# A change to a kernel

A Trainium2 kernel in raw Bass. Each change is traced through the code before it is run; then its result is given, and at the end why.

## The inputs

From the reference program:

~~~python
kernel_name = 'mk_macaron_d2_jaxref_r8_44bf91'
~~~

The reference program's inputs, by name, type and shape:

~~~text
L0_attn_x: float32 [8, 512, 128]
L0_attn_qkv_w: float32 [384, 128]
L0_attn_proj_w: float32 [128, 128]
L0_attn_alpha_log: float32 [16]
L0_attn_beta_log: float32 [16]
L0_ffn_router_w: float32 [8, 128]
L0_ffn_w1_all: float32 [8, 128, 128]
L0_ffn_w2_all: float32 [8, 128, 128]
L1_attn_in_proj_weight: float32 [384, 128]
L1_attn_in_proj_bias: float32 [384]
L1_attn_out_proj_weight: float32 [128, 128]
L1_attn_out_proj_bias: float32 [128]
L1_ffn_w_gate: float32 [352, 128]
L1_ffn_w_up: float32 [352, 128]
L1_ffn_w_down: float32 [128, 352]
~~~

## The kernel

This version passes the check below. Parts that the changes do not touch are left out, as marked.

~~~python
import concourse.bass as bass
import concourse.mybir as mybir
from contextlib import ExitStack
F32 = mybir.dt.float32
U32 = mybir.dt.uint32
ACT = mybir.ActivationFunctionType
ALU = mybir.AluOpType
AX = mybir.AxisListType.X
P = 128
B, T, C = 8, 512, 128
TPB = T // P
NT = B * TPB
GROUPS = B
E = 8
H, HD = 16, 8
CH = 32
NCH = P // CH
HQ = CH // HD
# ... lines 19 to 25 left out
ATT_EPS = 1e-6
# ... lines 27 to 33 left out
class Chain:
# ... lines 35 to 38 left out
    def add(self, ins):
# ... lines 40 to 44 left out
    def settle(self):
        self.need(self.k)
# ... lines 47 to 49 left out
def macaron(nc, x, qkv_w, proj_w, alpha_log, beta_log, router_w, w1, w2,
            in_w, in_b, out_w, out_b, w_gate, w_up, w_down, out):
    with ExitStack() as ctx:
# ... lines 53 to 64 left out
        pos = sb("pos", [P, T])
# ... lines 66 to 86 left out
        xnT = sb("xnT", [P, 8 * P])
# ... lines 88 to 100 left out
        phi_q = sb("phi_q", [P, T])
        phi_k = sb("phi_k", [P, T])
# ... lines 103 to 128 left out
        relu_q = work(0, T)
        hq = sb("hq", [P, TPB, FK])
        hqT = sb("hqT", [P, 2, 3, P])
        ps = ctx.enter_context(nc.psum_tensor("ps", [P, 8, 512], F32))
        def bank(k, *dims):
            n = 1
            for d in dims:
                n *= d
            v = ps[:, k, 0:n]
            if len(dims) == 2:
                v = v.rearrange("p (a b) -> p a b", a=dims[0])
            if len(dims) == 3:
                v = v.rearrange("p (a b c) -> p a b c", a=dims[0], b=dims[1])
            return v
# ... lines 143 to 145 left out
        s_rT_done, s_rT, s_wT_done, s_wT, s_sp, s_tie = [sem(n) for n in ("s_rT_done", "s_rT", "s_wT_done", "s_wT", "s_sp", "s_tie")]
        s_head, s_par = sem("s_head"), sem("s_par")
        s_prep_pe, s_prep_act, s_prep_dve = sem("s_prep_pe"), sem("s_prep_act"), sem("s_prep_dve")
# ... lines 149 to 168 left out
        S = {ph: {n: sem(f"{ph}_{n}") for n in NAMES + MORE[ph.split("_")[0]]} for ph in PHASES}
        wqkvT, projT, inT, woT = wT[:, 0:3, :], wT[:, 3, :], wT[:, 4:7, :], wT[:, 7, :]
        def tile_b(i, j):
# ... lines 172 to 203 left out
        def known_after(i, n):
            return type(i) is int and i >= n
# ... lines 206 to 214 left out
        def _(sp_q):
# ... lines 216 to 231 left out
            sp_q.dma_start(out_b_all[:, :], out_b.rearrange("(a f) -> a f", a=1).to_broadcast([P, C])).then_inc(s_par, 16)
# ... lines 233 to 247 left out
        def _(pool):
            prep = Chain(pool, s_prep_pool)
# ... lines 250 to 260 left out
            def ln_group(s, i, n):
                pool.wait_ge(s["var_ready"], i + 1)
                pool.sem_inc(s_passed, 1)
                nc.gpsimd.tensor_scalar(vareps[:, 0:n], meanvar[:, 0:n, 1], LN_EPS, None,
                                        ALU.add).then_inc(s["pool_chain"], 1)
                nc.gpsimd.tensor_scalar(negmean[:, 0:n], meanvar[:, 0:n, 0], -1.0, None,
                                        ALU.mult).then_inc(s["pool_chain"], 1)
# ... lines 268 to 271 left out
                nc.gpsimd.tensor_tensor(shift[:, 0:n], negmean[:, 0:n], rstd[:, 0:n],
                                        ALU.mult).then_inc(s["rstd_ready"], 1)
# ... lines 274 to 300 left out
            def linatt_prefix(s, i, side):
                st = state[:, side, :, :, :].rearrange("p j c f -> p (j c) f")
                pool.wait_ge(s["state_taken"], HQ * i + HQ)
                for k in range(1, TPB * NCH - 1):
                    nc.gpsimd.tensor_tensor(st[:, k, :], st[:, k, :], st[:, k - 1, :],
                                            ALU.add).then_inc(s["prefix_ready"], 1)
                    pool.wait_ge(s["prefix_ready"], i * (TPB * NCH - 2) + k)
            def slot_pairs(s, i, first=0, last=B):
                for b in range(first, last):
                    pool.wait_ge(s["pv_ready"], B * i + b + 1)
                    nc.gpsimd.tensor_tensor(prod[:, b, 0:B // 2, :], prod[:, b, 0:B // 2, :], prod[:, b, B // 2:B, :],
                                            ALU.add).then_inc(s["pair_ready"], 1)
            class FfnPool:
# ... lines 314 to 320 left out
                def layer_norm(self, g):
# ... lines 322 to 326 left out
                    nc.gpsimd.tensor_tensor(shift[:, 0:TPB], negmean[:, 0:TPB], rstd[:, 0:TPB],
                                            ALU.mult).then_inc(s["rstd_ready"], 1)
                def x_divide(self, g):
# ... lines 330 to 333 left out
                    nc.gpsimd.tensor_tensor(self.vb, self.rows, self.per_block(fq_x[4]), ALU.mult).then_inc(s["x_divided"], 1)
                def h_late(self, g):
                    pool.wait_ge(self.s["hq_ready"], g + 1)
                    nc.gpsimd.tensor_tensor(hq_blocks(EARLY, TPB - EARLY), by_block(fq_h[0], EARLY, TPB - EARLY),
                                            late(h_max[:, g % 2, :]), ALU.mult).then_inc(self.s["hq_late"], 1)
                def x_back(self, g):
# ... lines 340 to 344 left out
                    nc.gpsimd.tensor_tensor(self.quantized, self.vb, self.per_block(fq_x[3]), ALU.mult).then_inc(s["xq_ready"], 1)
# ... lines 346 to 404 left out
        def _(act):
# ... lines 406 to 418 left out
            def attention_weights_out(part):
                act.wait_ge(s_wT_done, part + 1)
                if part == 0:
                    nc.scalar.activation(wT[:, 0:4, :], bank(1, 4, P), ACT.Copy).then_inc(s_wT, 1)
                else:
                    nc.scalar.activation(wT[:, 4:7, :].rearrange("p a (h d) -> p a h d", d=HD),
                                         bank(1, 3 * P).rearrange("p (h a d) -> p a h d", a=3, d=HD), ACT.Copy)
                    nc.scalar.activation(wT[:, 7, :], bank(1, 4, P)[:, 3, :], ACT.Copy).then_inc(s_wT, 1)
            def heads_out():
                act.wait_ge(s_const, 1)
                nc.scalar.activation(headcols[:, H:2 * H], blockdiag[:, :].rearrange("p (h d) -> p h d", d=HD)[:, :, 0],
                                     ACT.Copy).then_inc(s_prep_act, 1)
            def fp4_weight_out(m):
# ... lines 432 to 438 left out
                a.then_inc(s_prep_act, 1)
# ... lines 440 to 445 left out
            def normalise(s, i, n, tile, begin=0, into=0, full=TPB):
                act.wait_ge(s["rstd_ready"], i + 1)
                for j in range(begin, n):
                    a = nc.scalar.activation(xn[:, into + j, :], tile(i, j), ACT.Identity,
                                             scale=rstd[:, j:j + 1], bias=shift[:, j:j + 1])
                if n != full // 2:
                    a.then_inc(s["xn_ready"], 1)
# ... lines 453 to 458 stand in the diff
                    nc.scalar.activation(exs[:, :, :], ex[:, :, :], ACT.Exp).then_inc(s["exp_ready"], 1)
                def body(i, more, side):
                    for e in range(E):
                        act.wait_ge(s["up_done"], i * E + e + 1)
                        nc.scalar.activation(relu_h[:, e % 2, :], bank(2 + e % 2, T), ACT.Relu).then_inc(s["relu_done"], 1)
                        act.wait_ge(s["relu_done"], i * E + e + 1)
                        act.wait_ge(s["down_done"], i * E + e + 1)
                        nc.scalar.activation(sq_h[:, e % 2, :], relu_h[:, e % 2, :], ACT.Square).then_inc(s["sq_ready"], 1)
                        if e == 2 and (first or type(i) is not int or i > 0):
                            gate_exp(i)
# ... lines 469 to 485 stand in the diff
                                x_offsets(nxt, 0)
                            if e == 5:
                                normalise(nxt, 1, TPB // 2, tile_n)
                            if e == 6:
                                normalise(nxt, 1, TPB, tile_n, TPB // 2)
                            if e == 7:
                                evac_xnT(nxt, 0)
                        if not first and known_after(i, GROUPS - 2) and more:
                            if e == 0:
                                heads_out()
                            if e in (1, 2):
# ... lines 497 to 510 stand in the diff
                else:
                    gate_exp(0)
# ... lines 513 to 521 left out
                body(GROUPS - 1, False, 1)
            def linatt(s, nxt):
                def ahead(i):
# ... lines 525 to 532 stand in the diff
                    nc.scalar.activation(k_tok[:, :, :], bank(3, TPB, C), ACT.Copy).then_inc(s["ktok_ready"], 1)
                    act.wait_ge(s["phiq_ready"], i + 1)
                    for hh in range(HQ):
                        nc.scalar.activation(q_bd[:, side, hh, :], phi_q[:, :], ACT.Copy,
                                             scale=headsel[:, hh:hh + 1]).then_inc(s["qbd_ready"], 1)
                def take_states(i, side):
                    act.wait_ge(s["state_done"], i + 1)
                    for g in range(HQ):
# ... lines 541 to 544 left out
                def body(i, side):
                    if not known_below(i, GROUPS - 1):
                        return
                    if known_below(i, GROUPS - 2):
                        ahead(i + 2)
                    else:
                        act.wait_ge(s["tr_done"], GROUPS)
                        normalise(nxt, 0, TPB, tile_b)
                    front(i + 1, 1 - side)
                    take_states(i + 1, 1 - side)
                    if known_below(i, GROUPS - 2):
# ... lines 556 to 562 stand in the diff
                evac_xnT(s, 1)
                linatt_bodies(act, body)
            def normal(s, first, g):
# ... lines 566 to 571 left out
                a.then_inc(s["xn_ready"], 1)
# ... lines 573 to 577 left out
            class AttFront:
                def __init__(self, s):
                    self.s = s
                def xnT_half(self, i, k):
                    act.wait_ge(self.s["tr_done"], 2 * i + k + 1)
                    nc.scalar.activation(xnT[:, T * k:T * k + T], bank(k, T), ACT.Copy).then_inc(self.s["xnT_ready"], 1)
                def take(self, i, n, dst, a):
                    act.wait_ge(self.s["lin_done"], 6 * i + n + 1)
                    half = dst[:, 4 * (n % 2):4 * (n % 2) + 4, :]
                    if a is None:
# ... lines 588 to 601 left out
            def att(s, front, nxt):
                def exp_half(i, k):
                    act.wait_ge(s["sub_ready"], 2 * i + k + 1)
# ... lines 605 to 610 left out
                def x_out(i, k):
                    act.wait_ge(s["proj_done"], 2 * i + k + 1)
                    act.sem_inc(s_passed, 1)
                    nc.scalar.activation(slots_t(i, 4 * k, 4), bank(k, 4, C), ACT.Copy).then_inc(s["out_free"], 1)
                def ahead(i):
                    act.wait_ge(s["tr_done"], 2 * i)
                    normalise(s, i, B, tile_t)
# ... lines 618 to 658 left out
            def ffn(s, first, front):
# ... lines 660 to 662 left out
                def x_out(g):
                    act.wait_ge(s["down_done"], g * TPB + TPB)
                    nc.scalar.activation(group_f(first, g), bank(7, TPB, C), ACT.Copy).then_inc(s["x_done"], 1)
# ... lines 666 to 713 left out
            moe(S["moe_a"], S["linatt"], tile_b, True)
# ... lines 715 to 721 left out
        def _(dve):
            prep = Chain(dve, s_prep_dve)
            def blocks(a):
                return a.rearrange("p (k w) -> p k w", w=BLK)
            class Fp4:
# ... lines 727 to 753 left out
                def divide(self):
                    self.ch.need(self.t)
                    nc.vector.tensor_tensor(blocks(self.v), self.src3, self.wide(self.rs),
                                            ALU.mult).then_inc(self.divided, 1)
# ... lines 758 to 764 left out
                def rescale(self):
                    self.ch.need(self.t)
                    nc.vector.tensor_tensor(self.dst3, blocks(self.v), self.wide(self.sl), ALU.mult).then_inc(self.last, 1)
            w4 = Fp4(prep, fq_h, fraw[:, :], blocks(fraw[:, :]), blocks(fraw[:, :]), s_fv, s_fm, 1, s_fq)
            def denominator_base():
# ... lines 770 to 773 left out
                prep.link(nc.vector.tensor_tensor(sp[:, 4, :], sp[:, 3, :], sp[:, 2, :], ALU.add))
                prep.link(nc.vector.tensor_scalar(sp[:, 5, :], sp[:, 4, :], 1e-6, None, ALU.add))
                prep.link(nc.vector.tensor_tensor(sp[:, 6, 0:1], sp[:, 5, 0:1], sp[:, 5, 1:2], ALU.mult))
                prep.link(nc.vector.tensor_scalar(sp[:, 7, 0:1], sp[:, 6, 0:1], float(HD) ** 0.5, None, ALU.mult))
                prep.link(nc.vector.tensor_scalar(pos[:, :], pos[:, :], sp[:, 7, 0:1], ATT_EPS, ALU.mult, ALU.max))
            def inverse_part(k):
                prep.add(nc.vector.reciprocal(pos[:, P * k:P * k + P], pos[:, P * k:P * k + P]))
            def ln_sums(ch, i, tiles, tile):
                for j in tiles:
                    ch.add(nc.vector.bn_stats(stats[:, j, :], tile(i, j)))
# ... lines 784 to 790 left out
            def ln_stats(s, ch, i, n, tile):
                ln_sums(ch, i, range(n), tile)
                ln_moments(s, ch, n)
            def x_scales(s, ch, g):
                dve.wait_ge(s["xn_ready"], g + 1)
# ... lines 796 to 799 left out
                    dve.wait_ge(s["xq_ready"], g)
                x4.nudged_scales()
                x4.inverse_out(s["x_inverse"])
# ... lines 803 to 808 stand in the diff
                    tb = tiebreak[:, :, :].rearrange("p a b -> p (a b)").unsqueeze(1).to_broadcast([P, TPB, E * E])
                    df = diff[:, :, :, :].rearrange("p j a b -> p j (a b)")
                    dve.wait_ge(s["logits_done"], i + 1)
                    copied = ch.add(nc.vector.tensor_copy(logits[:, :, :], bank(router_bank(first, i), TPB, E)))
                    between(0)
                    ch.need(copied)
                    ch.add(nc.vector.tensor_reduce(top[:, :], logits[:, :, :], AX, ALU.max))
                    for j in range(TPB):
                        l = logits[:, j, :]
                        compared = ch.add(nc.vector.tensor_tensor(diff[:, j, :, :], l.unsqueeze(1).to_broadcast([P, E, E]),
# ... lines 819 to 821 left out
                    nc.vector.tensor_tensor(ex[:, :, :], logits[:, :, :],
                                            top[:, :].unsqueeze(2).to_broadcast([P, TPB, E]),
                                            ALU.subtract).then_inc(s["sub_ready"], 1)
                    lifted = ch.add(nc.vector.scalar_tensor_tensor(df, df, TIE, tb, ALU.mult, ALU.add))
                    between(2)
                    ch.need(lifted)
                    ahead = ch.add(nc.vector.tensor_scalar(df, df, 0.0, None, ALU.is_gt))
                    between(3)
                    ch.need(ahead)
                    ch.link(nc.vector.tensor_reduce(rank[:, :, :], diff[:, :, :, :], AX, ALU.add))
                def gating_end(i):
                    dve.wait_ge(s["exp_ready"], i + 1)
                    ch.link(nc.vector.scalar_tensor_tensor(ex[:, :, :], rank[:, :, :], 2.0, exs[:, :, :],
                                                           ALU.is_lt, ALU.mult))
                    ch.link(nc.vector.tensor_reduce(den[:, :], ex[:, :, :], AX, ALU.add))
                    ch.link(nc.vector.reciprocal(den[:, :], den[:, :]))
                    ch.link(nc.vector.scalar_tensor_tensor(gates[:, :, :], ex[:, :, :], 0.5,
                                                           den[:, :].unsqueeze(2).to_broadcast([P, TPB, E]),
                                                           ALU.mult, ALU.mult))
                def body(i, more, ahead):
                    if not first and not more:
                        x_scales(nxt, ch, 0)
                    if first or type(i) is not int or i > 0:
                        gating_end(i)
                    def accumulate(e, j):
                        if j == 0:
                            dve.wait_ge(s["down_done"], i * E + e + 3)
                            dve.wait_ge(s["out_free"], i * E + e + 4)
                        t = nc.vector.scalar_tensor_tensor(tile_b(i, j), bank(4 + e % 4, TPB, C)[:, j, :],
                                                           gates[:, j, e:e + 1], tile_b(i, j), ALU.mult, ALU.add)
                        if j == TPB - 1:
                            t.then_inc(s["out_free"], 1)
                    for e in range(E):
                        if e == E - 1 and more:
                            gating(i + 1, lambda j: accumulate(E - 1, j))
# ... lines 857 to 871 stand in the diff
                                w4.divide()
                            if (i, e) == (0, 6):
                                w4.snap()
# ... lines 875 to 877 left out
                                w4.rescale()
                        if not more and not first:
                            if e == 0:
# ... lines 881 to 890 stand in the diff
                        dve.wait_ge(s_x0, 16)
                        ln_stats(s, ch, 0, TPB, tile_b)
                        dve.wait_ge(s_x1, 16)
                        dve.wait_ge(s["xn_ready"], 1)
                        ln_stats(s, ch, 1, TPB, tile_b)
# ... lines 896 to 911 left out
                    dve.wait_ge(s["out_free"], GROUPS * E + 4)
                return gating, gating_end, run
# ... lines 914 to 928 stand in the diff
                                            bank(2 + g, TPB * HQ, CH),
                                            causal[:, :].unsqueeze(1).to_broadcast([P, TPB * HQ, CH]),
                                            ALU.mult).then_inc(s["probs_ready"], 1)
                def pick(i, half, side):
                    dve.wait_ge(s["att_done"], 2 * i + half + 1)
                    both = ps[:, 6:8, :].rearrange("p c (j h n) -> p (c j) h n", j=TPB, h=HQ)
                    nc.vector.tensor_scalar(picked[:, :, :], both[:, :, 0, :], headsel[:, 0:1], None,
                                            ALU.mult).then_inc(s["pick_part"], 1)
                    for hh in range(1, HQ - 1):
                        dve.wait_ge(s["pick_part"], 6 * i + 3 * half + hh)
                        nc.vector.scalar_tensor_tensor(picked[:, :, :], both[:, :, hh, :], headsel[:, hh:hh + 1],
                                                       picked[:, :, :], ALU.mult, ALU.add).then_inc(s["pick_part"], 1)
                    dve.wait_ge(s["pick_part"], 6 * i + 3 * half + 3)
                    for a in range(2):
                        c = 2 * half + a
                        t = nc.vector.scalar_tensor_tensor(attT[:, side, :, CH * c:CH * c + CH],
                                                           bank(6 + a, TPB, HQ * CH)[:, :, CH * (HQ - 1):CH * HQ],
                                                           headsel[:, HQ - 1:HQ], picked[:, TPB * a:TPB * a + TPB, :],
                                                           ALU.mult, ALU.add)
                    t.then_inc(s["attT_ready"], 1)
                def residual(i):
                    dve.wait_ge(s["proj_done"], i + 1)
                    nc.vector.tensor_tensor(group_b(i), bank(1, TPB, C), group_b(i), ALU.add).then_inc(s["x_done"], 1)
# ... lines 952 to 962 stand in the diff
                        ln_stats(s, ch, i + 3, TPB, tile_b)
                        assert ch.k == PER["linatt"], ("linatt", ch.k)
                    elif i == GROUPS - 3:
                        ch.start(i * PER["linatt"] + pre)
                        dve.wait_ge(s["xn_ready"], GROUPS)
                        ln_stats(nxt, ch, 0, TPB, tile_b)
# ... lines 969 to 971 left out
                    if not (type(i) is int and i == 0):
# ... lines 973 to 976 left out
                    if not more:
                        gating_end(0)
                        dve.wait_ge(s_fw, 80)
# ... lines 980 to 987 stand in the diff
                scores(0, 1, 0)
                pre = ch.k
                linatt_bodies(dve, body)
                dve.wait_ge(nxt["xn_ready"], 1)
                ln_stats(nxt, ch, 1, TPB, tile_b)
                residual(GROUPS - 1)
                dve.wait_ge(s["x_done"], GROUPS)
            def att_sums(ch, i):
# ... lines 996 to 998 left out
                if i > 0:
                    dve.wait_ge(s["xn_ready"], i)
                ln_moments(s, ch, B)
            def att(s, nxt, ch, nxt_ch):
                def qk(i, b):
# ... lines 1004 to 1006 left out
                    nc.vector.tensor_tensor(prod[:, b, :, :], kT[:, :, :],
                                            qT[:, b, :].unsqueeze(1).to_broadcast([P, B, P]),
                                            ALU.mult).then_inc(s["qk_ready"], 1)
                def less_max(i, k):
# ... lines 1011 to 1014 left out
                    nc.vector.tensor_tensor(sc[:, 4 * k:4 * k + 4, :, :], scores,
                                            red[:, 4 * k:4 * k + 4, :].unsqueeze(2).to_broadcast([P, 4, B, H]),
                                            ALU.subtract).then_inc(s["sub_ready"], 1)
# ... lines 1018 to 1023 left out
                def pv(i, b):
# ... lines 1025 to 1027 left out
                    nc.vector.tensor_tensor(prod[:, b, :, :].rearrange("p a (h d) -> p a h d", h=H),
# ... lines 1029 to 1031 left out
                                            ALU.mult).then_inc(s["pv_ready"], 1)
                def body(i, more, ahead2):
                    less_max(i, 0)
                    if ahead2:
                        dve.wait_ge(s["xn_ready"], i + 2)
                        ln_stats(s, ch, i + 2, B, tile_t)
                    elif more:
                        dve.wait_ge(s["xn_ready"], TPB)
                        dve.wait_ge(s["out_free"], 3)
# ... lines 1041 to 1049 left out
                    if not more:
                        dve.wait_ge(s["out_free"], 4)
# ... lines 1052 to 1060 left out
                dve.sem_inc(s["out_free"], 2)
# ... lines 1062 to 1072 left out
            def ffn(s, first, ch, att_ch):
                v, m = fq_h[0], fq_h[1]
                h_inv = fq_h[4]
                def sums(g):
                    if not first:
                        i, k = order_f(False, g)
                        dve.wait_ge(S["att"]["out_free"], 2 * i + k + 3)
# ... lines 1080 to 1087 left out
                def body(g):
# ... lines 1089 to 1092 left out
                    nc.vector.tensor_tensor(h3.rearrange("p (j k) w -> p j k w", k=KB),
                                            silu_g[:, :, :].rearrange("p j (k w) -> p j k w", w=BLK),
                                            ps[:, 2:6, 0:FI].rearrange("p j (k w) -> p j k w", w=BLK),
                                            ALU.mult).then_inc(s["hid_done"], 1)
# ... lines 1097 to 1103 left out
                    nc.vector.scalar_tensor_tensor(blocks(v), h3, 6.0 * (1.0 - NUDGE),
                                                   h_inv[:, :].unsqueeze(2).to_broadcast([P, NBH, BLK]),
                                                   ALU.mult, ALU.mult).then_inc(s["h_divided"], 1)
# ... lines 1107 to 1113 left out
                    snapped = ch.add(nc.vector.scalar_tensor_tensor(v, m, MAGIC, v, ALU.max, ALU.add))
                    ch.need(snapped)
                    unbiased = ch.add(nc.vector.scalar_tensor_tensor(v, m, MAGIC, v, ALU.max, ALU.subtract))
# ... lines 1117 to 1119 left out
                    nc.vector.tensor_tensor(hq_blocks(0, EARLY), by_block(v, 0, EARLY), early(largest),
                                            ALU.mult).then_inc(s["hq_ready"], 1)
# ... lines 1122 to 1127 left out
            moe(S["moe_a"], S["linatt"], tile_b, True)[-1]()
# ... lines 1129 to 1137 left out
        def _(pe):
            pe.wait_ge(s_ident, 1)
            pe.wait_ge(s_r, 16)
            nc.tensor.transpose(bank(1, E), rraw[:, :], ident[0:E, 0:E]).then_inc(s_rT_done, 1)
# ... lines 1142 to 1148 stand in the diff
                    t = nc.tensor.transpose(bank(1, 4, P)[:, k, :], wraw[:, 4 * part + k, :], ident[:, :])
                t.then_inc(s_wT_done, 1)
            def fp4_weight_turned(m):
                if m == 0:
                    pe.wait_ge(s_fq, 1)
                if m == 1:
                    pe.wait_ge(S["moe_b"]["sub_ready"], GROUPS - 1)
                if m == 2:
                    pe.wait_ge(s_prep_act, 3)
# ... lines 1158 to 1161 left out
            def mm(o, a, b, start=True, stop=True, **kw):
                return nc.tensor.matmul(o, a, b, start=start, stop=stop, **kw)
            def tok(j):
                return xnT[:, P * j:P * j + P]
            def transposes(s, i):
                pe.wait_ge(s["xn_ready"], i + 1)
                for j in range(TPB):
                    t = nc.tensor.transpose(bank(0, TPB, P)[:, j, :], xn[:, j, :], ident[:, :])
                t.then_inc(s["tr_done"], 1)
# ... lines 1171 to 1175 left out
            def gate_up(s, g, j, k=1):
                if j == 0:
                    pe.wait_ge(s["xnT_ready"], g + 1)
                if g * TPB + j > 0:
                    pe.wait_ge(s["silu_ready"], g * TPB + j)
                mm(bank(k, FI), tok(j), gateT[:, 0:FI]).then_inc(s["gate_done"], 1)
# ... lines 1182 to 1194 stand in the diff
                def up(i, e, side):
                    if e >= 2:
                        pe.wait_ge(s["relu_done"], i * E + e - 1)
                    mm(bank(2 + e % 2, T), w1_sb[:, e, :], xnT[:, T * side:T * side + T]).then_inc(s["up_done"], 1)
                def down(i, e):
                    pe.wait_ge(s["sq_ready"], i * E + e + 1)
                    if first or type(i) is not int or i > 0 or e >= 4:
                        pe.wait_ge(s["out_free"], i * E + e + 1)
                    for j in range(TPB):
                        t = mm(bank(4 + e % 4, TPB, C)[:, j, :], sq_h[:, e % 2, P * j:P * j + P], w2_sb[:, e, :])
                    t.then_inc(s["down_done"], 1)
                def body(i, more, side, begun=0):
                    for e in range(begun, E):
# ... lines 1208 to 1211 left out
                        elif more:
                            pe.wait_ge(s["relu_done"], i * E + E - 1)
                            up(i + 1, 0, 1 - side)
                        down(i, e)
                        if e == 5 and more:
# ... lines 1217 to 1225 stand in the diff
                        if not first and not more and e == 6:
                            x_transposes(nxt, 0)
                def run():
# ... lines 1229 to 1243 left out
                    body(GROUPS - 2, True, 0)
                    body(GROUPS - 1, False, 1)
                return router, up, down, run
# ... lines 1247 to 1262 stand in the diff
                        pe.wait_ge(s["probs_ready"], HQ * (i - 1) + 2)
                    for j in range(TPB):
                        t = nc.tensor.transpose(bank(3, TPB, P)[:, j, :], phi_k[:, P * j:P * j + P], ident[:, :])
                    t.then_inc(s["kT_done"], 1)
                def states(i, side):
                    pe.wait_ge(s["vtok_ready"], i + 1)
                    pe.wait_ge(s["ktok_ready"], i + 1)
                    if type(i) is not int or i > 0:
                        pe.wait_ge(s["probs_ready"], HQ * (i - 1) + HQ)
                    pe.sem_inc(s_passed, 1)
                    for j in range(TPB):
                        for c in range(NCH):
                            r = slice(CH * c, CH * c + CH)
                            t = mm(bank(2 + c, TPB, P)[:, j, :], k_tok[r, j, :], v_tok[r, side, j, :],
                                   tile_position=(CH * c, 0))
                    t.then_inc(s["state_done"], 1)
                def scores(i, side, pair):
                    if pair == 0:
                        pe.wait_ge(s["qbd_ready"], HQ * i + HQ)
                        pe.wait_ge(s["state_taken"], HQ * i + HQ)
                        pe.sem_inc(s_passed, 1)
                    for j in range(TPB):
                        for c in range(NCH):
                            cols = slice(P * j + CH * c, P * j + CH * c + CH)
                            for g in (2 * pair, 2 * pair + 1):
                                r = slice(CH * g, CH * g + CH)
                                t = mm(bank(2 + g, TPB, P)[CH * c:CH * c + CH, j, :], phi_k[r, cols],
                                       q_bd[r, side, :, cols], tile_position=(CH * g, CH * c))
                    t.then_inc(s["score_done"], 1)
                def within(i, half, side):
                    if half == 0:
                        pe.wait_ge(s["probs_ready"], HQ * i + HQ)
# ... lines 1295 to 1318 left out
                def project_out(i, side, more):
                    pe.wait_ge(s["attT_ready"], 2 * i + 2)
                    if more:
                        pe.wait_ge(s["phik_ready"], i + 3)
# ... lines 1323 to 1325 left out
                def body(i, side):
                    more = known_below(i, GROUPS - 1)
                    if more:
                        project_in(i + 1)
# ... lines 1330 to 1337 left out
                    if not (type(i) is int and i == 0):
# ... lines 1339 to 1341 left out
                    if more:
                        pe.wait_ge(s["reluq_ready"], i + 2)
# ... lines 1344 to 1349 left out
                    across(i, 1, side)
                    if more:
                        scores(i + 1, 1 - side, 1)
# ... lines 1353 to 1360 stand in the diff
                transposes(s, 1)
                scores(0, 0, 0)
                scores(0, 0, 1)
                linatt_bodies(pe, body)
                project_out(GROUPS - 1, 1, False)
            class AttFront:
                def __init__(self, s):
                    self.s = s
                def transposes_b(self, i):
                    pe.wait_ge(self.s["xn_ready"], i + 1)
                    if type(i) is not int:
                        pe.wait_ge(self.s["out_free"], 2 * i)
# ... lines 1373 to 1376 left out
                def slot(self, i, n):
                    if type(i) is not int or 6 * i + n - 1 > 0:
                        pe.wait_ge(self.s["lin_ready"], 6 * i + n - 1)
                def make_qk(self, i):
                    for n in range(4):
                        if n < 2:
                            pe.wait_ge(self.s["xnT_ready"], 2 * i + n + 1)
                        self.slot(i, n)
                        mm(bank(2 + n % 2, T), inT[:, 1 - n // 2, :],
                           xnT[:, T * (n % 2):T * (n % 2) + T]).then_inc(self.s["lin_done"], 1)
# ... lines 1387 to 1406 left out
            def att(s, front, nxt):
# ... lines 1408 to 1413 left out
                def bias_out(i, more):
                    pe.wait_ge(s["xnT_ready"], 2 * i + (4 if more else 2))
                    if not more:
                        pe.wait_ge(s["out_free"], 2 * i + 2)
# ... lines 1418 to 1461 left out
            def ffn(s, first, front):
# ... lines 1463 to 1468 left out
                def x_under(g):
                    if g > 0:
                        pe.wait_ge(s["x_done"], g)
                    if not first:
                        i, k = order_f(False, g)
                        pe.wait_ge(S["att"]["out_free"], 2 * i + k + 3)
# ... lines 1475 to 1511 left out
                if first:
                    pe.wait_ge(S["moe_b"]["sub_ready"], GROUPS)
                    pe.wait_ge(S["moe_b"]["relu_done"], E * GROUPS)
                    for j in range(TPB):
                        if j == 2:
                            pe.wait_ge(S["moe_b"]["out_free"], 4 + E * (GROUPS - 1) + 6)
                        gate_up(s, 0, j)
                    x_transposes(s, 1)
                else:
                    pe.wait_ge(S["att"]["out_free"], 2 * TPB + 1)
                    x_transposes(s, 1)
                    pe.wait_ge(S["att"]["out_free"], 2 * TPB + 2)
# ... lines 1524 to 1553 left out
~~~

## The check

Each version is built for the chip and then run in the instruction-level simulator with its race detector on. The run must end, and the outputs must be finite and agree with the reference within bounds. A version can fail by a data race, a semaphore race, a deadlock, NaN or inf, wrong values, a read of memory that it has not written, or a refusal by the build. The simulator fills memory that was never written with NaN and refuses most reads of bytes that still belong to an earlier tile. The race detector takes semaphore waits and drains, with what follows from them, as order. Queue order serves between TensorE's matmuls and transposes, except in the row-tile case below; on another engine it does not order a compute instruction's write after an earlier compute instruction's read, whatever the distance. It also counts as data races, when nothing orders them, two engines on one PSUM bank and 32-partition quadrant, reads included; two matmuls from different row tiles of one tiling mode into one bank and quadrant; and two Pool instructions in which different Q7 cores both read or both write the same 16 partitions, the cores being counted from each operand's start partition. A wait on an engine's compute instruction covers its earlier compute instructions. Most reads of SBUF or PSUM bytes last written under another tensor's name are refused, padding included.

## Change 1, to the kernel above

~~~diff
--- before.py
+++ after.py
@@ -453,6 +453,9 @@
             def evac_xnT(s, i, side=0, k=0):
                 act.wait_ge(s["tr_done"], i + 1)
                 nc.scalar.activation(xnT[:, T * side:T * side + T], bank(k, T), ACT.Copy).then_inc(s["xnT_ready"], 1)
+            def queries_out(s, i):
+                act.wait_ge(s["q_done"], i + 1)
+                nc.scalar.activation(relu_q, bank(0, T), ACT.Relu).then_inc(s["reluq_ready"], 1)
             def moe(s, nxt, tile_n, first):
                 def gate_exp(i):
                     act.wait_ge(s["sub_ready"], i + 1)
@@ -469,17 +472,23 @@
                         if e == 5 and not first and type(i) is int and i == 0:
                             act.wait_ge(s_fv, 1)
                             magnitude(fq_h[0][:, 0:6 * P + FK], fq_h[1][:, 0:6 * P + FK]).then_inc(s_fm, 1)
-                        if e in (3, 4) and (more or first):
+                        if e in (3, 4) and more:
                             if e == 3:
                                 act.wait_ge(s["tr_done"], i + 1)
                             n = (e - 2) * TPB // 2
-                            if more:
-                                normalise(s, i + 1, n, tile_b, n - TPB // 2)
-                            else:
-                                normalise(nxt, 0, n, tile_n, n - TPB // 2)
+                            normalise(s, i + 1, n, tile_b, n - TPB // 2)
+                        if not more and e == 0:
+                            normalise(nxt, 0, TPB, tile_n, TPB // 2)
+                        if first and not more:
+                            if e == 2:
+                                evac_xnT(nxt, 0)
+                            if e == 5:
+                                queries_out(nxt, 0)
+                            if e == 6:
+                                normalise(nxt, 1, TPB // 2, tile_n)
+                            if e == 7:
+                                normalise(nxt, 1, TPB, tile_n, TPB // 2)
                         if not first and not more:
-                            if e == 0:
-                                normalise(nxt, 0, TPB, tile_n, TPB // 2)
                             if e == 3:
                                 x_squares(nxt, 0)
                             if e == 4:
@@ -497,14 +506,12 @@
                                 fp4_weight_out(e - 1)
                             if e == 5:
                                 fp4_weight_out(2)
-                            if e == 7:
-                                normalise(nxt, 0, TPB // 2, tile_n)
+                        if known_after(i, GROUPS - 2) and more and e == 7:
+                            normalise(nxt, 0, TPB // 2, tile_n)
                         if e == 6 and more:
                             evac_xnT(s, i + 1, 1 - side)
-                        if e == 6 and not more and first:
-                            evac_xnT(nxt, 0)
-                        if first and not more and e in (2, 4):
-                            attention_weights_out(e // 2 - 1)
+                        if first and known_after(i, GROUPS - 2) and more and e in (2, 5):
+                            attention_weights_out(e // 3)
                 if first:
                     normalise(s, 0, TPB, tile_b)
                     evac_xnT(s, 0)
@@ -525,8 +532,8 @@
                     act.wait_ge(s["tr_done"], i)
                     normalise(s, i, TPB, tile_b)
                 def front(i, side):
-                    act.wait_ge(s["q_done"], i + 1)
-                    nc.scalar.activation(relu_q, bank(0, T), ACT.Relu).then_inc(s["reluq_ready"], 1)
+                    if type(i) is not int or i > 0:
+                        queries_out(s, i)
                     act.wait_ge(s["v_done"], i + 1)
                     nc.scalar.activation(v_tok[:, side, :, :], bank(2, TPB, C), ACT.Copy).then_inc(s["vtok_ready"], 1)
                     act.wait_ge(s["kT_done"], i + 1)
@@ -556,7 +563,6 @@
                         evac_xnT(s, i + 2)
                     else:
                         evac_xnT(nxt, 0)
-                ahead(1)
                 front(0, 0)
                 act.wait_ge(s["state_zero"], 1)
                 take_states(0, 0)
@@ -803,6 +809,15 @@
             def x_snap(s, g):
                 dve.wait_ge(s["x_sized"], 2 * g + 2)
                 nc.vector.tensor_tensor(fq_x[0], fq_x[1], fq_x[0], ALU.add).then_inc(s["x_snapped"], 1)
+            def keys(s, i):
+                dve.wait_ge(s["k_done"], i + 1)
+                nc.vector.tensor_scalar(phi_k[:, :], bank(1, T), 0.0, ATT_EPS, ALU.max, ALU.add).then_inc(s["phik_ready"], 1)
+            def queries(s, i):
+                dve.wait_ge(s["reluq_ready"], i + 1)
+                if type(i) is int and i == 0:
+                    prep.settle()
+                nc.vector.scalar_tensor_tensor(phi_q[:, :], relu_q, ATT_EPS, pos[:, :],
+                                               ALU.add, ALU.mult).then_inc(s["phiq_ready"], 1)
             def moe(s, nxt, tile_n, first):
                 ch = Chain(dve, s["dve_chain"])
                 def gating(i, between):
@@ -857,15 +872,20 @@
                         else:
                             for j in range(TPB):
                                 accumulate(e, j)
-                        if more and e == (5 if ahead or first else 4):
+                        if more and e == (5 if ahead else 4):
                             dve.wait_ge(s["xn_ready"], i + 2)
                             if ahead:
                                 ln_stats(s, ch, i + 2, TPB, tile_b)
                             else:
                                 ln_stats(nxt, ch, 0, TPB, tile_n)
-                        if e == 5 and not more and first:
-                            dve.wait_ge(nxt["xn_ready"], 1)
-                            ln_stats(nxt, ch, 1, TPB, tile_n)
+                        if not more and first:
+                            if e == 2:
+                                dve.wait_ge(nxt["xn_ready"], 1)
+                                ln_stats(nxt, ch, 1, TPB, tile_n)
+                            if e == 4:
+                                keys(nxt, 0)
+                            if e == 6:
+                                queries(nxt, 0)
                         if not first and type(i) is int and i < 2:
                             if (i, e) == (0, 1):
                                 w4.inverse()
@@ -881,10 +901,12 @@
                                 ln_stats(nxt, ch, 1, TPB, tile_n)
                             if e == 2:
                                 x_snap(nxt, 0)
-                        if first and not more and e == 0:
+                        if first and more and not ahead and e == 0:
                             denominator_base()
-                        if first and not more and e in (1, 2, 3, 4):
+                        if first and more and not ahead and e in (1, 2):
                             inverse_part(e - 1)
+                        if first and not more and e < 2:
+                            inverse_part(e + 2)
                 def run():
                     dve.sem_inc(s["out_free"], 4)
                     if first:
@@ -914,15 +936,6 @@
             def linatt(s, nxt, follow):
                 gating, gating_end, _ = follow
                 ch = Chain(dve, s["dve_chain"])
-                def keys(i):
-                    dve.wait_ge(s["k_done"], i + 1)
-                    nc.vector.tensor_scalar(phi_k[:, :], bank(1, T), 0.0, ATT_EPS, ALU.max, ALU.add).then_inc(s["phik_ready"], 1)
-                def queries(i):
-                    dve.wait_ge(s["reluq_ready"], i + 1)
-                    if type(i) is int and i == 0:
-                        prep.settle()
-                    nc.vector.scalar_tensor_tensor(phi_q[:, :], relu_q, ATT_EPS, pos[:, :],
-                                                   ALU.add, ALU.mult).then_inc(s["phiq_ready"], 1)
                 def scores(i, g, side):
                     dve.wait_ge(s["score_done"], 2 * i + g // 2 + 1)
                     nc.vector.tensor_tensor(probs[:, side, g, :, :, :].rearrange("p j h n -> p (j h) n"),
@@ -952,11 +965,11 @@
                 def body(i, side):
                     more = known_below(i, GROUPS - 1)
                     if more:
-                        keys(i + 1)
+                        keys(s, i + 1)
                     scores(i, 2, side)
                     scores(i, 3, side)
                     if more:
-                        queries(i + 1)
+                        queries(s, i + 1)
                     if known_below(i, GROUPS - 3):
                         ch.start(i * PER["linatt"] + pre)
                         dve.wait_ge(s["xn_ready"], i + 3)
@@ -980,8 +993,6 @@
                         w4.largest()
                         w4.scales()
                     pick(i, 1, side)
-                keys(0)
-                queries(0)
                 dve.wait_ge(s["xn_ready"], 2)
                 ln_stats(s, ch, 2, TPB, tile_b)
                 scores(0, 0, 0)
@@ -1142,7 +1153,7 @@
             def attention_weights_turned(part):
                 if part == 0:
                     pe.wait_ge(s_w, 64)
-                    pe.wait_ge(S["moe_a"]["sub_ready"], GROUPS)
+                    pe.wait_ge(S["moe_a"]["sub_ready"], GROUPS - 1)
                 else:
                     pe.wait_ge(s_wT, 1)
                 for k in range(4):
@@ -1182,13 +1193,29 @@
                 if g > 0 and j == 0:
                     pe.wait_ge(s["hid_done"], g)
                 mm(bank(2 + j, FI), tok(j), upT[:, 0:FI]).then_inc(s["up_done"], 1)
+            def keys_in(s, i):
+                pe.wait_ge(s["xnT_ready"], i + 1)
+                if type(i) is not int or i > 1:
+                    pe.wait_ge(s["pick_part"], 6 * (i - 2) + 4)
+                mm(bank(1, T), wqkvT[:, 1, :], xnT[:, 0:T]).then_inc(s["k_done"], 1)
+            def queries_in(s, i):
+                mm(bank(0, T), wqkvT[:, 0, :], xnT[:, 0:T]).then_inc(s["q_done"], 1)
+            def values_in(s, i):
+                if type(i) is not int or i > 0:
+                    pe.wait_ge(s["probs_ready"], HQ * (i - 1) + 1)
+                for j in range(TPB):
+                    t = mm(bank(2, TPB, C)[:, j, :], tok(j), wqkvT[:, 2, :])
+                t.then_inc(s["v_done"], 1)
             def moe(s, nxt, first):
                 def router(i, side):
                     pe.wait_ge(s["xnT_ready"], i + 1)
                     if not first and type(i) is int and i == 1:
                         pe.wait_ge(S["linatt"]["x_done"], GROUPS)
-                    if not first and known_after(i, GROUPS - 1):
-                        pe.wait_ge(s_prep_act, 4)
+                    if known_after(i, GROUPS - 1):
+                        if first:
+                            pe.wait_ge(s_wT, 2)
+                        else:
+                            pe.wait_ge(s_prep_act, 4)
                     for j in range(TPB):
                         t = mm(bank(router_bank(first, i), TPB, E)[:, j, :], tok(TPB * side + j), rT[:, :])
                     t.then_inc(s["logits_done"], 1)
@@ -1217,9 +1244,18 @@
                             if begun:
                                 pe.wait_ge(s["sub_ready"], 1)
                             transposes(s, i + 1)
-                        if e == 5 and not more and first:
-                            transposes(nxt, 0)
-                        if first and not more and e in (1, 3):
+                        if first and not more:
+                            if e == 1:
+                                transposes(nxt, 0)
+                            if e == 3:
+                                pe.wait_ge(s["sub_ready"], GROUPS)
+                                keys_in(nxt, 0)
+                            if e == 4:
+                                queries_in(nxt, 0)
+                            if e == 6:
+                                pe.wait_ge(s["relu_done"], E * i + E - 1)
+                                values_in(nxt, 0)
+                        if first and known_after(i, GROUPS - 2) and more and e in (1, 3):
                             attention_weights_turned(e // 2)
                         if not first and known_after(i, GROUPS - 2) and more and e in (0, 1, 4):
                             fp4_weight_turned((e + 1) // 2)
@@ -1247,16 +1283,9 @@
             def linatt(s, nxt, follow):
                 router, up, down, _ = follow
                 def project_in(i):
-                    pe.wait_ge(s["xnT_ready"], i + 1)
-                    if type(i) is not int or i > 1:
-                        pe.wait_ge(s["pick_part"], 6 * (i - 2) + 4)
-                    mm(bank(1, T), wqkvT[:, 1, :], xnT[:, 0:T]).then_inc(s["k_done"], 1)
-                    mm(bank(0, T), wqkvT[:, 0, :], xnT[:, 0:T]).then_inc(s["q_done"], 1)
-                    if type(i) is not int or i > 0:
-                        pe.wait_ge(s["probs_ready"], HQ * (i - 1) + 1)
-                    for j in range(TPB):
-                        t = mm(bank(2, TPB, C)[:, j, :], tok(j), wqkvT[:, 2, :])
-                    t.then_inc(s["v_done"], 1)
+                    keys_in(s, i)
+                    queries_in(s, i)
+                    values_in(s, i)
                 def turn_keys(i):
                     pe.wait_ge(s["phik_ready"], i + 1)
                     if type(i) is not int or i > 0:
@@ -1353,8 +1382,6 @@
                     else:
                         up(0, 1, 0)
                         down(0, 0)
-                pe.wait_ge(s_wT, 2)
-                project_in(0)
                 turn_keys(0)
                 states(0, 0)
                 pe.wait_ge(s["reluq_ready"], 1)
~~~

### Trace

1. The diff in order.
 - ACT: new `queries_out` (bank 0 to `relu_q`).
 - ACT moe: for `moe_a`, the `nxt` group 0 normalise moves to body 6 e=7 and body 7 e=0. The `xnT` evacuation moves to e=2, `queries_out` to e=5, group 1 normalise to e=6 and 7. `attention_weights_out` moves to body 6, e=2 and 5.
 - ACT linatt: `front` skips the queries for i=0, and `ahead(1)` goes.
 - DVE: `keys` and `queries` are hoisted, and run at e=4 and e=6 of body 7. Group 1 statistics move to e=2, group 0 statistics to body 6 e=4. `denominator_base` moves to body 6 e=0, and `inverse_part` to e=1, 2 and body 7 e=0, 1. `keys(0)`, `queries(0)` leave linatt.
 - PE: weight transposes (bank 1) move to body 6 e=1, 3. `router(7)` waits `s_wT` 2. `transposes(nxt,0)` runs at e=1, `keys_in` (bank 1) at e=3, `queries_in` (bank 0) at e=4, `values_in` (bank 2) at e=6. Linatt loses its `s_wT` wait and `project_in(0)`.

2. Weights. PE body 6 e=1 waits `sub_ready` >= 7, so group 6 logits have left their bank. Part 1 at e=3 waits `s_wT` 1, given by ACT at e=2 (2//3 = 0). ACT e=5 gives part 1 (5//3 = 1). `router(7)` waits `s_wT` 2 before more logits, and this also orders `wqkvT` ahead of `keys_in`. Closed.

3. Normalise group 0. At body 6 e=7, `n == full // 2`, so nothing is incremented. At body 7 e=0, n=4 with begin=2 raises `xn_ready` to 1. ACT has already waited `tr_done` >= 8 in `evac_xnT(s, 7)` at e=6, so PE has finished reading `xn`. The statistics come from DVE at body 6 e=4, behind `xn_ready` >= 8, which ACT gives at its own e=4. No cycle.

4. Transposes at body 7 e=1 overwrite bank 0. The last reader was ACT's evacuation at body 6 e=6, earlier than the activation that raised `nxt["xn_ready"]`. Closed. ACT e=2 then writes `xnT` side 0. PE's earlier reads of side 0 precede the `tr_done` increment, and group 7 uses side 1.

5. Does `keys_in` at e=3 meet logits in bank 1? It waits `sub_ready` >= 8, so group 7's copy is over. `queries_in` into bank 0 follows the `xnT_ready` wait. `values_in` into bank 2 waits `relu_done` >= 56+7 = 63, the relu of e=6, the last user of bank 2; `up(7,7)` is bank 3. All three are closed.

6. Deadlock check over body 7. ACT e=0 feeds PE e=1, which feeds ACT e=2, then PE e=3, then DVE e=4. PE e=4 feeds ACT e=5, then DVE e=6. PE e=6 waits ACT's relu of e=6, whose `up` was issued earlier. `down(7,4)` waits `out_free` >= 61 = 4+57, the accumulate of (7,0), which DVE performs before it waits for `k_done`. No loop.

7. DVE preparation. `inverse_part` runs with k=0, 1 in body 6 and k=2, 3 in body 7, so all four quarters are made. `prep.settle()` still stands before `phi_q` reads `pos`. The first waits of `denominator_base` and the other users of `work(0, T)` are left out; neither can be judged.

8. Group 1 normalise at e=6, 7 replaces `ahead(1)`. The `tr_done` >= 1 wait was made at e=2, and `rstd_ready` >= 2 comes from the DVE statistics of e=2. The second half gives `xn_ready` = 2. Closed.

9. The removed `keys(0)` at the start of linatt had a second effect. It came after every DVE accumulate of `moe_a`, so `phik_ready` >= 1 in `turn_keys(0)` told PE that banks 4 to 7 were free. Now `keys(nxt, 0)` stands at e=4 of body 7, so that wait covers accumulates through (7,4) only. Which banks does PE write next?

10. `turn_keys(0)` writes bank 3. Its last reader, relu(7,7), is covered because `down(7,7)` waited `sq_ready`. Then `states(0, 0)` writes `bank(2 + c, TPB, P)`, which is banks 2, 3, 4, 5. The last moe readers there are `accumulate(7, e)` on `bank(4 + e % 4, ...)`: e=4 reads bank 4, e=5 reads bank 5. Bank 4 is covered by `phik_ready`. Bank 5 needs accumulate (7,5), which DVE issues after `keys`.

11. Other edges to PE. The last `out_free` wait is in `down(7,7)`: >= 56+7+1 = 64 = 4+60, which is accumulate (7,3). `states` waits `vtok_ready` and `ktok_ready`, both from ACT. ACT reaches those copies through `v_done` and `kT_done`, both PE's. Its wait on `phiq_ready`, which would cover accumulates to (7,6), stands after the `k_tok` copy that raises `ktok_ready`. ACT's other late waits on other engines are `up_done`, `down_done`, `q_done` and `rstd_ready` >= 2 (DVE e=2). `state_zero` follows `front`. The `reluq_ready` wait on PE follows `states` and is ACT's increment anyway. The DVE wait for `out_free` >= 68 holds only DVE. `pe.sem_inc(s_passed, 1)` waits for nothing.

12. So PE's write of bank 5 for c=3 and DVE's read of bank 5 in accumulate (7,5) have no order. All 128 partitions are touched by both, so every quadrant coincides. The Trainium skill's PSUM page says that a TensorE write beside a VectorE read in one bank and quadrant is a collision the hardware does not arbitrate, and that a semaphore must guard the bank.

13. Later uses are better covered: `scores` waits `qbd_ready`, behind `phiq_ready`. That does not help `states`, which comes earlier in PE's queue.

14. Weighing: semaphore counts, chain values and operand legality hold, and no cycle was found. The one definite gap is bank 5 between `accumulate(7, 5)` and `states(0, 0)`, lost when `keys(0)` moved ahead of the last accumulates. Timing may often leave the numbers right, but the race detector judges by order. The forecast is a data race on PSUM.

Verdict before the run: it fails with a data race (chance of passing: 7 in 100).

### Result

The version failed with a data race.

~~~text
PsumBankConflict: PSUM bank conflict (core 0): PE WRITE(ps) and the earlier DVE READ(ps) both use PSUM bank 5, partitions 0-31, and nothing orders them: the earlier instruction is DVE instruction #451 and engine PE is only synchronized with DVE instructions through #447.
Prior Instruction I-3103 : DVE TensorScalarPtr out=[dt.float32@x_sb_set+3968:[[4096, 128], [1, 128]]] in=[dt.float32@ps_set+2944:[[4096, 128], [1, 128]], dt.float32@gates_set+29:[[32, 128], [1, 1]], dt.float32@x_sb_set+3968:[[4096, 128], [1, 128]]] op0=AluOpType.mult reverse0=False op1=AluOpType.add reverse1=False apply_transpose=False is_tensor_scalar_addr=False is_scalar_tensor_tensor=True is_tensor_tensor_scan=False negate_second_output=False  update:S[moe_a_out_free]++1
Current Instruction I-5397 :  PE Matmult out=[dt.float32@ps_set+2560:[[4096, 128], [1, 128]]] in=[dt.float32@v_tok_set+98304:[[1024, 32], [1, 128]], dt.float32@k_tok_set+49152:[[512, 32], [1, 128]]] start_tensor_calc=True stop_tensor_calc=True tile_size=(32, 128) tile_position=(96, 0) 
~~~

## Trying a fix

Steps 10 to 12 found it. DVE #451 reads `ps` offset 2944, bank 5, as `accumulate(7, 5)`, j=3; `keys` is likely #447, the last that PE is synchronized with. PE I-5397 writes offset 2560 in `states(0, 0)`, c=3. PE needs `moe_a` `out_free` >= 66 first.

~~~diff
--- before.py
+++ after.py
@@ -1384,4 +1384,5 @@
                         down(0, 0)
                 turn_keys(0)
+                pe.wait_ge(S["moe_a"]["out_free"], 4 + E * (GROUPS - 1) + 6)
                 states(0, 0)
                 pe.wait_ge(s["reluq_ready"], 1)
~~~

Accumulate (7,5) raises `out_free` to 4 + 56 + 6 = 66, so the wait covers banks 4 and 5. DVE needs only `down(7, 5)` for it, issued earlier by PE, so no cycle forms. The later increments follow DVE's own waits for 66 and 67, so they cannot race with this wait. Banks 6 and 7 are covered through `phiq_ready` and `probs_ready`. The main risk is a hidden second fault, such as an early write of `relu_q` over another user of `work(0, T)`. Chance of passing: 80 in 100.

The patched version passed the check.

The pass confirms that the wait orders bank 5; the patched version was not run on a chip. It is a cure and keeps all of the change, but the `states(0, 0)` products for banks 2 to 4 now wait for (7,5) too. "DVE needs only `down(7, 5)` for it" is too narrow: `keys(nxt, 0)`, earlier in DVE's queue, waits `k_done`, which PE also issued earlier. Reading its `down_done` wait for 64 as `down(7, 5)` rests on left-out lines. So does the statement on banks 6 and 7, since PE's first writes there are not printed.

## Why change 1 failed

The deciding rule, in the check and the Trainium skill's PSUM page, is that two engines may not use one bank and quadrant unordered. Of the awaited engine's own compute, a wait on a compute instruction's increment covers only what that engine issued up to the instruction that made the increment.

Before the change, linatt's `keys(0)` followed every accumulate of `moe_a`, so the wait on `phik_ready` in `turn_keys(0)` also protected banks 4 to 7. If the accesses meet, that page gives error 1004 and wrong data, so a chip is exposed (not run).

The trace in hindsight. The forecast of the trace was right, and by the reported pair. Steps 9 to 12 decided it, and they hold. Recounted: 64 = 4+60 is accumulate (7,3), 63 = 56+7 is the relu of (7,6), and 61 = 4+57 is accumulate (7,0). Step 5 takes the logits bank as bank 1, though `router_bank` is not printed; step 7 left `denominator_base` and `work` open. The patched version's pass settles both for the simulator. Step 11's search of ACT's waits rests partly on left-out lines, and the message bears out its result.

To carry over. When an instruction whose semaphore increment another engine waits on moves earlier in its queue, list which older accesses that wait used to cover and recheck each PSUM bank that the waiting engine, or an engine ordered only through it, uses afterwards, and each SBUF range where such a use conflicts with one of those accesses.
